# A change to a kernel

A Trainium2 kernel in raw Bass for eight cores. Each change is traced through the code before it is run; then its result is given, and at the end why.

## The inputs

From the reference program:

~~~python
kernel_name = 'mk_recurrent_d1_jaxref_2048_1ffdc4'
~~~

The reference program's inputs, by name, type and shape, before any split over the cores:

~~~text
L0_attn_x: float32 [8, 2048, 2048]
L0_attn_Wqkv: float32 [2048, 6144]
L0_attn_bqkv: float32 [6144]
L0_attn_Wo: float32 [2048, 2048]
L0_attn_bo: float32 [2048]
L0_ffn_router_weight: float32 [16, 2048]
L0_ffn_e_bias: float32 [16]
L0_ffn_w_up: float32 [16, 2048, 1024]
L0_ffn_w_down: float32 [16, 1024, 2048]
L0_ffn_shared_up: float32 [2048, 4096]
L0_ffn_shared_down: float32 [4096, 2048]
~~~

## The kernel

This version passes the check below. Parts that the changes do not touch are left out, as marked.

~~~python
import math
from contextlib import ExitStack
import numpy as np
import concourse.bass as bass
import concourse.mybir as mybir
from concourse.bass_utils import run_bass_kernel_spmd
F32 = mybir.dt.float32
BF16 = mybir.dt.bfloat16
I32 = mybir.dt.int32
AF = mybir.ActivationFunctionType
ALU = mybir.AluOpType
AX = mybir.AxisListType
S = 2048
DM = 2048
NH, HS = 16, 128
NE = 16
IM = 1024
NT = 16
RSQ = 1.0 / math.sqrt(HS)
NIC = 4 * IM // 128
NSLOT = 47
RANK_AT = 37
ONEHOT_AT = 87
class K:
    pass
def declare(nc, ctx):
    k = K()
    k.nc = nc
    def din(name, shape):
        return nc.dram_tensor(name, shape, F32, kind="ExternalInput").ap()
# ... lines 31 to 41 left out
    k.out_d = nc.dram_tensor("out", [S, DM], F32, kind="ExternalOutput").ap()
    k.xn_d = nc.dram_tensor("xn_scr", [S, DM], BF16, kind="Internal").ap()
    k.y_d = nc.dram_tensor("y_scr", [NSLOT * 128, DM], F32, kind="Internal").ap()
    k.o_d = nc.dram_tensor("o_scr", [8, HS, NH, 256], BF16, kind="Internal").ap()
    k.a_d = nc.dram_tensor("a_scr", [8, 128, NIC, 256], BF16, kind="Internal").ap()
    k.rc_d = nc.dram_tensor("routed_scr", [S, DM], F32, kind="Internal").ap()
    def sb(name, shape, dt):
        return ctx.enter_context(nc.sbuf_tensor(name, shape, dt)).ap()
# ... lines 50 to 52 left out
    k.idf = sb("ident_f", [128, 128], F32)
    k.idb = sb("ident_b", [128, 128], BF16)
    k.mask = sb("mask_add", [128, 128], BF16)
    k.ob2 = sb("o_stage", [128, 2, 256], BF16)
    k.rwT = sb("rwT", [128, NT, NE], F32)
    k.bq_cols = sb("bq_cols", [128, 48], F32)
    k.bq_sc = sb("bq_sc", [128, NH], F32)
    k.ebias = sb("ebias_bc", [128, NE], F32)
    k.utri = sb("utri", [128, 128], BF16)
# ... lines 62 to 67 left out
    def ps(name, shape, dt):
        return ctx.enter_context(nc.psum_tensor(name, shape, dt)).ap()
    k.psA = ps("psA", [128, 512], F32)
    k.psB = ps("psB", [128, 512], F32)
    k.psAB = [k.psA, k.psB]
    k.psC = ps("psC", [128, 2048], F32)
    k.psD = ps("psD", [128, 1024], BF16)
    psE = ps("psE", [128, 512], F32)
    k.psE = psE
    k.psO = [psE[:, 0:256], psE[:, 256:512]]
    def view(off, shape, dt):
        n = math.prod(shape[1:]) * (2 if dt == BF16 else 4)
        a = wk[:, off // 2:(off + n) // 2]
        if dt != BF16:
            a = a.bitcast(dt)
        if len(shape) == 3:
            a = a.rearrange("p (a b) -> p a b", b=shape[2])
        if len(shape) == 4:
            a = a.rearrange("p (a b c) -> p a b c", b=shape[2], c=shape[3])
        return a
    k.xb = [view(0, [128, DM], F32), view(8192, [128, DM], F32)]
    k.xn = [view(16384, [128, DM], F32), view(24576, [128, DM], F32)]
# ... lines 90 to 98 left out
    k.A = view(20480, [128, S], BF16)
    k.at = view(24576, [128, NT, 256], BF16)
    k.slab = [view(56448 + c * 4096, [128, NT, 128], BF16) for c in range(3)]
    k.y = view(32768, [128, DM], F32)
# ... lines 103 to 106 left out
    k.aT = view(54272, [128, 8, 128], BF16)
    k.xgT = view(68736, [128, NT, 128], BF16)
# ... lines 109 to 112 left out
    def table(i, n=256):
        return rt[:, i * 256:i * 256 + n]
# ... lines 115 to 137 left out
    k.ab = [view(0, [128, NIC, 256], BF16), xf[:, 24576:32768].rearrange("p (a b) -> p a b", b=256)]
    k.obk = [view(16384 + b * 8192, [128, NH, 256], BF16) for b in range(2)]
    k.xt = [view(32768 + b * 2048, [128, 512], F32) for b in range(3)]
    k.rt = [view(38912 + b * 2048, [128, 512], F32) for b in range(3)]
# ... lines 142 to 145 left out
    def sem(name):
        return ctx.enter_context(nc.semaphore(name))
    k.s_const = sem("s_const")
    k.d_ebias, k.d_bq = sem("d_ebias"), sem("d_bq")
    k.d_rst = [sem("d_rst0"), sem("d_rst1")]
    k.s_bqT, k.s_bqc, k.s_rwTp, k.s_rwT = sem("s_bqT"), sem("s_bqc"), sem("s_rwTp"), sem("s_rwT")
    k.d_x = [sem("d_x0"), sem("d_x1")]
    k.s_ln, k.s_sq, k.s_lnv, k.s_rs, k.s_xn = sem("s_ln"), sem("s_sq"), sem("s_lnv"), sem("s_rs"), sem("s_xn")
    k.s_tx, k.s_xnT, k.s_xt32, k.s_rt = sem("s_tx"), sem("s_xnT"), sem("s_xt32"), sem("s_rt")
    k.s_cst, k.s_lgT, k.s_lg = sem("s_cst"), sem("s_lgT"), sem("s_lg")
    k.s_sig, k.s_r, k.s_rank, k.s_tok, k.s_tab = sem("s_sig"), sem("s_r"), sem("s_rank"), sem("s_tok"), sem("s_tab")
    k.d_xnd = [sem("d_xnd0"), sem("d_xnd1")]
    k.d_xg, k.d_y = [sem("d_xg0"), sem("d_xg1")], [sem("d_y0"), sem("d_y1")]
    k.d_wu, k.d_wd = [sem("d_wu0"), sem("d_wu1")], sem("d_wd")
    k.s_u1, k.s_r1, k.s_a, k.s_d2, k.s_y = sem("s_u1"), sem("s_r1"), sem("s_a"), sem("s_d2"), sem("s_y")
    k.s_tf, k.s_tc = sem("s_tf"), sem("s_tc")
    k.d_su, k.d_as, k.d_rg, k.d_rc = [sem("d_su0"), sem("d_su1")], [sem("d_as0"), sem("d_as1")], [sem("d_rg0"), sem("d_rg1")], sem("d_rc")
    k.s_su, k.s_rl, k.s_sqs, k.s_rg = sem("s_su"), sem("s_rl"), sem("s_sqs"), sem("s_rg")
    k.d_sl, k.d_o = [sem(f"d_sl{c}") for c in range(3)], [sem("d_o0"), sem("d_o1")]
    k.s_qk, k.s_qke, k.s_s, k.s_mx = sem("s_qk"), sem("s_qke"), sem("s_s"), sem("s_mx")
    k.s_exp, k.s_rc, k.s_A, k.s_pv, k.s_O = sem("s_exp"), sem("s_rc"), sem("s_A"), sem("s_pv"), sem("s_O")
    k.d_wq, k.d_ab = [sem("d_wq0"), sem("d_wq1")], [sem("d_ab0"), sem("d_ab1")]
    k.d_Bo, k.d_xt, k.d_rt = sem("d_Bo"), [sem(f"d_xt{b}") for b in range(3)], [sem(f"d_rt{b}") for b in range(3)]
    k.d_out = [sem(f"d_out{b}") for b in range(3)]
    k.s_fP, k.s_fS, k.s_p, k.s_t, k.s_gl, k.s_pg, k.s_ob = (
        sem("s_fP"), sem("s_fS"), sem("s_p"), sem("s_t"), sem("s_gl"), sem("s_pg"), sem("s_ob"))
    return k
def groups(i):
    return [(r0, min(8, i + 1 - r0)) for r0 in range(0, i + 1, 8)]
def places(n):
    for c in range(12):
        if c % 2 == 1:
            yield c
    for i in range(NT + 1):
        yield 12 + 2 * i
        if i >= 4:
            yield 13 + 2 * i
def place_parts():
    table, p = {}, 0
    for n in range(NH):
        for w in places(n):
            if (n, w) >= (0, 12 + 2 * 8) and p < NSLOT * 11:
                table[n, w] = (p // 11, p % 11)
                p += 1
    assert p == NSLOT * 11, p
    return table
PARTS = place_parts()
def count_transposes():
    no = {}
    for n in range(NH):
        for w in range(12 + 2 * (NT + 1)):
            i = (w - 12) // 2
            if (n, w) in PARTS:
                slot, j = PARTS[n, w]
                if j < 2:
                    no["x", slot, j] = len(no)
                if j == 6:
                    no["a", slot] = len(no)
            if w >= 12:
                if i == 0:
                    no["v", n, w - 12] = len(no)
                elif w % 2 == 0 or i - 1 >= 8:
                    no["p", n, i - 1, w % 2] = len(no)
    return no
T_NO = count_transposes()
def last_group(n, i):
    return T_NO["p", n, i, len(groups(i)) - 1]
def prog_pool(k, g):
    r_tok, r_w, r_y = [g.alloc_register(x) for x in ("r_tok", "r_w", "r_y")]
    g.reg_mov(r_tok, S - 1)
    g.reg_mov(r_w, NE * IM - 1)
    g.reg_mov(r_y, NSLOT * 128 - 1)
    g.memset(k.idf, 0.0).then_inc(k.s_const, 1)
    g.memset(k.idb, 0.0).then_inc(k.s_const, 1)
    g.memset(k.mask, 0.0).then_inc(k.s_const, 1)
    g.memset(k.utri, 1.0).then_inc(k.s_const, 1)
    g.memset(k.ones, 1.0).then_inc(k.s_const, 1)
    def iota(out, pattern, base, mult):
        g.iota(out, pattern=pattern, base=base, channel_multiplier=mult,
               allow_small_or_imprecise_dtypes=True).then_inc(k.s_const, 1)
    iota(k.eidxm, [[1, NE]], -99, 0)
    iota(k.gidxm, [[1, 4]], -99, 0)
    iota(k.iop, [[1, 128]], 0, 0)
    iota(k.ios, [[1, NSLOT]], 0, 0)
    iota(k.tokid, [[128, NT]], 0, 1)
    iota(k.iu, [[128, NT]], 0, 1)
# ... lines 232 to 248 left out
    def load_slab(n, c):
        if n > 0:
            g.wait_ge(k.s_qk, (n - 1) * 12 + 4 * (c + 1))
            g.wait_ge(k.d_sl[c], 32 * n)
        col = ((c + 2) % 3) * DM + n * 128
        src = k.wqkv_d[:, col:col + 128].rearrange("(ht p) c2 -> p ht c2", p=128)
        for h in range(2):
            g.dma_start(k.slab[c][:, h * 8:h * 8 + 8, :], src[:, h * 8:h * 8 + 8, :]).then_inc(k.d_sl[c], 16)
    def gather_rows(s):
        if s >= 2:
            g.wait_ge(k.s_tf, T_NO["x", s - 2, 1] + 1)
            g.wait_ge(k.d_xg[s % 2], 16 * (s // 2))
        g.indirect_dma_start(out=k.xg[s % 2], out_offset=None, in_=k.xn_d,
                             in_offset=bass.IndirectOffsetOnAxis(ap=k.tok[:, s:s + 1], axis=0),
                             bounds_check=r_tok, oob_is_err=False).then_inc(k.d_xg[s % 2], 16)
    up_rows = k.wup_d.rearrange("e (h two) c -> (e h) (two c)", two=2)
    dn_rows = k.wdn_d.rearrange("e i h -> (e i) h")
    def gather_up(s, h):
        if s > 0:
            g.wait_ge(k.s_u1, 4 * (s - 1) + 3 + h)
        for cc in range(4 * h, 4 * h + 4):
            g.indirect_dma_start(out=k.wU[:, cc, :], out_offset=None, in_=up_rows,
                                 in_offset=bass.IndirectOffsetOnAxis(ap=k.idx[:, s, cc:cc + 1], axis=0),
                                 bounds_check=r_w, oob_is_err=False).then_inc(k.d_wu[h], 16)
    def gather_down(s):
        if s > 0:
            g.wait_ge(k.s_d2, 4 * s)
        for ii in range(8):
            g.indirect_dma_start(out=k.wD[:, ii, :], out_offset=None, in_=dn_rows,
                                 in_offset=bass.IndirectOffsetOnAxis(ap=k.idx[:, s, ii:ii + 1], axis=0),
                                 bounds_check=r_w, oob_is_err=False).then_inc(k.d_wd, 16)
    def slot_loads(s, j):
        if j == 1 and s + 2 < NSLOT:
            gather_rows(s + 2)
        if s + 1 < NSLOT:
            if j == 4:
                gather_up(s + 1, 0)
            if j == 5:
                gather_up(s + 1, 1)
            if j == 10:
                gather_down(s + 1)
    for n in range(NH):
        for w in range(12 + 2 * (NT + 1)):
            if n == 0 and w == 12:
                g.wait_ge(k.s_tab, 1)
                g.wait_ge(k.d_xnd[0], 16 * 8)
                g.wait_ge(k.d_xnd[1], 16 * 8)
# ... lines 296 to 303 left out
            if (n, w) in PARTS:
                slot_loads(*PARTS[n, w])
    g.wait_ge(k.s_d2, 4 * NSLOT)
    def load_su(q):
        if q >= 2:
            g.wait_ge(k.s_su, 8 * (q - 1))
            g.wait_ge(k.d_su[q % 2], 16 * (q // 2))
        src = k.shup_d[:, q * 256:q * 256 + 256].rearrange("(ht p) c -> p ht c", p=128)
        g.dma_start(k.su[q % 2], src).then_inc(k.d_su[q % 2], 16)
    def load_wq(hq, part):
        rows = k.shdn_d if part < 4 else k.wo_d
        r0 = part % 4 * 1024
        src = rows[r0:r0 + 1024, hq * 512:hq * 512 + 512].rearrange("(a p) c -> p a c", p=128)
        g.dma_start(k.wq[hq % 2][:, part * 8:part * 8 + 8, :], src).then_inc(k.d_wq[hq % 2], 16)
    def load_block(q):
        g.dma_start(k.ab[q % 2], k.a_d[q % 8]).then_inc(k.d_ab[q % 2], 16)
        g.dma_start(k.obk[q % 2], k.o_d[q % 8]).then_inc(k.d_ab[q % 2], 16)
    load_su(0)
    load_su(1)
    g.wait_ge(k.s_y, 4 * NSLOT)
    g.wait_ge(k.s_O, NH * 8)
    for b in range(2):
        g.wait_ge(k.d_o[b], 16 * NH * 4)
        g.wait_ge(k.d_y[b], 16 * NSLOT)
    for q in range(NT):
        for c in range(2):
# ... lines 330 to 333 left out
            g.indirect_dma_start(out=k.rg[c], out_offset=None, in_=k.y_d,
                                 in_offset=bass.IndirectOffsetOnAxis(ap=k.pos_i[:, c, q:q + 1], axis=0),
                                 bounds_check=r_y, oob_is_err=False).then_inc(k.d_rg[c], 16)
        if q + 2 < NT:
            load_su(q + 2)
# ... lines 339 to 360 left out
def prog_sp(k, s):
# ... lines 362 to 367 left out
    for tt in range(NT):
        if tt >= 2:
            s.wait_ge(k.s_xn, tt - 1)
        s.dma_start(k.xb[tt % 2], k.x_d[tt * 128:(tt + 1) * 128, :]).then_inc(k.d_x[tt % 2], 16)
    def store_y(slot, h):
        s.wait_ge(k.s_y, 4 * slot + 2 * h + 2)
        s.dma_start(k.y_d[slot * 128:(slot + 1) * 128, h * 1024:h * 1024 + 1024],
                    k.y[:, h * 1024:h * 1024 + 1024]).then_inc(k.d_y[h], 16)
    for n in range(NH):
        for w in range(12 + 2 * (NT + 1)):
            if (n, w) in PARTS and PARTS[n, w][1] in (8, 10):
                slot, j = PARTS[n, w]
                store_y(slot, (j - 8) // 2)
            if w > 16 and w % 4 == 1:
                p = (w - 17) // 4
                P = n * 8 + p
                s.wait_ge(k.s_O, P + 1)
                s.dma_start(k.o_d[p, :, n, :],
                            k.ob2[:, P % 2, :]).then_inc(k.d_o[P % 2], 16)
    s.wait_ge(k.s_O, NH * 8)
    s.wait_ge(k.s_tc, len(T_NO))
    s.dma_start(k.Bo, k.bo_d.rearrange("(o n) -> o n", o=1).partition_broadcast(128)).then_inc(k.d_Bo, 16)
    for ic in range(NIC):
        s.wait_ge(k.s_sqs, 4 * (ic + 1))
        s.dma_start(k.a_d[:, :, ic, :].rearrange("b p t -> p b t"),
                    k.ast[ic % 2].rearrange("p (b t) -> p b t", t=256)).then_inc(k.d_as[ic % 2], 16)
        if ic % 2 == 1:
# ... lines 395 to 398 left out
    for j in range(66):
        if j < 64:
            b, r0, c0 = j % 3, (j % 16) * 128, (j // 16) * 512
            if j >= 3:
                s.wait_ge(k.s_ob, j - 2)
                s.wait_ge(k.d_xt[b], 16 * (j // 3))
                s.wait_ge(k.d_rt[b], 16 * (j // 3))
            s.dma_start(k.xt[b], k.x_d[r0:r0 + 128, c0:c0 + 512]).then_inc(k.d_xt[b], 16)
            s.dma_start(k.rt[b], k.rc_d[r0:r0 + 128, c0:c0 + 512]).then_inc(k.d_rt[b], 16)
        if j >= 2:
            i = j - 2
            b, r0, c0 = i % 3, (i % 16) * 128, (i // 16) * 512
            s.wait_ge(k.s_ob, i + 1)
            s.dma_start(k.out_d[r0:r0 + 128, c0:c0 + 512], k.ot[b]).then_inc(k.d_out[b], 16)
    s.wait_ge(k.d_out[0], 16 * 22)
    s.wait_ge(k.d_out[1], 16 * 21)
    s.wait_ge(k.d_out[2], 16 * 21)
def prog_pe(k, t):
    t.wait_ge(k.s_const, 16)
    t.wait_ge(k.d_bq, 16)
    t.transpose(k.psA[:, 0:48], k.bstage, k.idf[0:48, 0:48]).then_inc(k.s_bqT, 1)
    for ht in range(NT):
        t.wait_ge(k.d_rst[ht % 2], 16 * (ht // 2 + 1))
        if ht > 0:
            t.wait_ge(k.s_rwT, ht)
        t.transpose(k.psB[:, 0:16], k.rst[:, ht % 2, :], k.idf[0:16, 0:16]).then_inc(k.s_rwTp, 1)
    t.wait_ge(k.s_bqc, 1)
    t.wait_ge(k.s_rwT, NT)
    for tp in range(8):
        t.wait_ge(k.s_xn, 2 * tp + 2)
        for ht in range(NT):
# ... lines 430 to 435 left out
            t.wait_ge(k.s_xt32, i + 1)
            if ht == 0 and tp > 0:
                t.wait_ge(k.s_cst, 2 * tp)
            t.matmul(k.psA[0:16, 0:256], k.rwT[:, ht, :], k.xt32[ht % 2],
                     start=(ht == 0), stop=(ht == NT - 1)).then_inc(k.s_rt, 1)
        for j in range(2):
            t.wait_ge(k.s_cst, 2 * tp + j + 1)
            if tp + j > 0:
                t.wait_ge(k.s_lg, 2 * tp + j)
            t.transpose(k.psB[:, 0:16], k.cstage, k.idf[0:16, 0:16]).then_inc(k.s_lgT, 1)
    def ranks():
        t.wait_ge(k.s_r, RANK_AT)
        t.wait_ge(k.s_lg, NT)
        t.wait_ge(k.s_cst, NT)
        t.matmul(k.psA[:, 0:256], k.utri, k.T[14].bitcast(BF16)[:, 0:256], start=True, stop=True)
        t.matmul(k.psB[:, 0:256], k.ones, k.T[14].bitcast(BF16)[:, 0:256], start=True, stop=True).then_inc(k.s_rank, 1)
    def token_table():
        t.wait_ge(k.s_r, ONEHOT_AT)
        for c in range(2):
            for tt in range(NT):
                mm = t.matmul(k.psE[:, 0:NSLOT], k.ohA[c][:, tt, :], k.ohB[c][:, tt, :],
                              start=(c + tt == 0), stop=(c == 1 and tt == NT - 1))
        mm.then_inc(k.s_tok, 1)
    def to_bank(no, blocks):
        if no > 0:
            t.wait_ge(k.s_tc, no)
        for b, block in enumerate(blocks):
            mm = t.transpose(k.psD[:, b * 128:b * 128 + 128], block, k.idb)
        mm.then_inc(k.s_tf, 1)
    def slot_part(s, j):
        if j < 2:
            t.wait_ge(k.d_xg[s % 2], 16 * (s // 2 + 1))
            rows = k.xg[s % 2].rearrange("p (cc q par) -> p cc par q", par=2, q=128)
            to_bank(T_NO["x", s, j], [rows[:, b // 2, b % 2, :] for b in range(8 * j, 8 * j + 8)])
        elif j < 6:
            c, h = (j - 2) // 2, j % 2
            if j == 2:
                t.wait_ge(k.s_tc, T_NO["x", s, 1] + 1)
                if s == 0:
                    t.wait_ge(k.s_tab, 1)
            if s > 0 and h == 0:
                t.wait_ge(k.s_y, 4 * s - 1 + c)
            t.wait_ge(k.d_wu[h], 64 * (s + 1))
            for b in range(8 * h, 8 * h + 8):
                mm = t.matmul(k.psAB[c], k.xgT[:, b, :],
                              k.wU[:, b // 2, b % 2 * 1024 + c * 512:b % 2 * 1024 + c * 512 + 512],
                              start=(b == 0), stop=(b == NT - 1))
            mm.then_inc(k.s_u1, 1)
        elif j == 6:
            t.wait_ge(k.s_a, 2 * (s + 1))
            to_bank(T_NO["a", s], [k.a[:, b * 128:b * 128 + 128] for b in range(8)])
        else:
            c = j - 7
            t.wait_ge(k.s_tc, T_NO["a", s] + 1)
            t.wait_ge(k.d_wd, 128 * (s + 1))
            if c >= 2:
                t.wait_ge(k.s_y, 4 * s + c - 1)
            for ii in range(8):
                mm = t.matmul(k.psAB[c % 2], k.aT[:, ii, :], k.wD[:, ii, c * 512:c * 512 + 512],
                              start=(ii == 0), stop=(ii == 7))
            mm.then_inc(k.s_d2, 1)
    t.wait_ge(k.s_xnT, 128)
    t.wait_ge(k.s_xt32, 128)
    for n in range(NH):
        for c in range(12):
            if c % 4 == 0:
                t.wait_ge(k.d_sl[c // 4], 32 * (n + 1))
            if c >= 4:
                t.wait_ge(k.s_qke, n * 12 + c - 3)
            elif n > 0:
                t.wait_ge(k.s_exp, n * NT)
            for ht in range(NT):
                mm = t.matmul(k.psC[:, c % 4 * 512:c % 4 * 512 + 512], k.slab[c // 4][:, ht, :],
                              k.xnT[:, ht, c % 4 * 512:c % 4 * 512 + 512], start=(ht == 0), stop=(ht == NT - 1))
            mm.then_inc(k.s_qk, 1)
            if n == 0 and c == 5:
                ranks()
            if (n, c) in PARTS:
                slot_part(*PARTS[n, c])
        if n == 0:
            token_table()
        for i in range(NT + 1):
            if i < NT:
                if i == 0:
                    t.wait_ge(k.s_qke, n * 12 + 12)
                else:
                    t.wait_ge(k.s_exp, n * NT + i)
                for b in range(i // 4 + 1):
                    w = min(512, (i + 1) * 128 - b * 512)
                    t.matmul(k.psC[:, b * 512:b * 512 + w], k.q[:, i * 128:i * 128 + 128],
                             k.kk[:, b * 512:b * 512 + w], start=True, stop=(b < i // 4))
                t.matmul(k.psC[:, i * 128:i * 128 + 128], k.idb, k.mask, start=False, stop=True).then_inc(k.s_s, 1)
            for g in range(2):
                if (n, 12 + 2 * i + g) in PARTS:
                    slot_part(*PARTS[n, 12 + 2 * i + g])
                if i == 0:
                    t.wait_ge(k.s_qke, n * 12 + 4)
                    to_bank(T_NO["v", n, g], [k.A[:, (g * 8 + b) * 128:(g * 8 + b) * 128 + 128] for b in range(8)])
                elif g < len(groups(i - 1)):
                    r0, nb = groups(i - 1)[g]
                    t.wait_ge(k.s_A, n * NT + i)
                    to_bank(T_NO["p", n, i - 1, g], [k.A[:, (r0 + b) * 128:(r0 + b) * 128 + 128] for b in range(nb)])
            if i >= 2 and i % 2 == 0:
                p = i // 2 - 1
                P = n * 8 + p
                if P == 0:
                    t.wait_ge(k.s_tab, 1)
                if P >= 2:
                    t.wait_ge(k.s_O, P - 1)
                t.wait_ge(k.s_tc, last_group(n, i - 1) + 1)
                for kb in range(2 * p + 1):
                    t.matmul(k.psO[P % 2], k.v[:, kb, :], k.at[:, kb, :], start=(kb == 0), stop=False)
                t.matmul(k.psO[P % 2][:, 128:256], k.v[:, 2 * p + 1, :], k.at[:, 2 * p + 1, 128:256],
                         start=False, stop=True).then_inc(k.s_pv, 1)
    t.wait_ge(k.s_exp, NH * NT)
    for ic in range(NIC):
        q = ic // 2
        t.wait_ge(k.d_su[q % 2], 16 * (q // 2 + 1))
        for tc in range(4):
            i = ic * 4 + tc
            if i >= 4:
                t.wait_ge(k.s_rl, i - 3)
            for ht in range(NT):
                mm = t.matmul(k.psC[:, tc * 512:tc * 512 + 512], k.su[q % 2][:, ht, ic % 2 * 128:ic % 2 * 128 + 128],
                              k.xnT[:, ht, tc * 512:tc * 512 + 512], start=(ht == 0), stop=(ht == NT - 1))
            mm.then_inc(k.s_su, 1)
    t.wait_ge(k.s_rl, 4 * NIC)
    for j in range(64):
# ... lines 564 to 571 left out
        for n in range(NH):
            mm = t.matmul(psP, k.obk[q % 2][:, n, t0:t0 + 128], k.wq[hq % 2][:, NIC + n, :],
                          start=(n == 0), stop=(n == NH - 1))
        mm.then_inc(k.s_fP, 1)
        if j >= 2:
            t.wait_ge(k.s_t, j - 1)
        psS = k.psC[:, j % 2 * 512:j % 2 * 512 + 512]
        for ic in range(NIC):
            mm = t.matmul(psS, k.ab[q % 2][:, ic, t0:t0 + 128], k.wq[hq % 2][:, ic, :],
                          start=(ic == 0), stop=(ic == NIC - 1))
        mm.then_inc(k.s_fS, 1)
def prog_act(k, a):
    st = k.st
    for tp in range(8):
        for j in range(2):
# ... lines 587 to 595 left out
            if tp > 0:
                a.wait_ge(k.s_tx, 16 * tp)
                a.wait_ge(k.d_xnd[j], 16 * tp)
            a.activation(k.xn[j], k.xb[j], AF.Identity, bias=st[:, o + 4:o + 5],
                         scale=st[:, o + 3:o + 4]).then_inc(k.s_xn, 1)
        for ht in range(NT):
# ... lines 602 to 605 left out
            a.activation(k.xt32[ht % 2], k.psC[:, (ht % 4) * 512:(ht % 4) * 512 + 256],
                         AF.Identity).then_inc(k.s_xt32, 1)
    a.wait_ge(k.s_lg, NT)
    a.activation(k.T[0], k.logits.rearrange("p a b -> p (a b)"), AF.Sigmoid).then_inc(k.s_sig, 1)
    def slot_part(s, j):
        if j < 2:
            a.wait_ge(k.s_tf, T_NO["x", s, j] + 1)
            if s > 0:
                a.wait_ge(k.s_u1, 4 * s)
            a.activation(k.xgT[:, j * 8:j * 8 + 8, :].rearrange("p a b -> p (a b)"), k.psD,
                         AF.Identity).then_inc(k.s_tc, 1)
        if j in (3, 5):
            c = (j - 3) // 2
            a.wait_ge(k.s_u1, 4 * s + 2 * c + 2)
            if s + c > 0:
                a.wait_ge(k.s_a, 2 * s + c)
            a.activation(k.r, k.psAB[c], AF.Relu).then_inc(k.s_r1, 1)
        if j >= 7:
            c = j - 7
            a.wait_ge(k.s_d2, 4 * s + c + 1)
            if s > 0:
                a.wait_ge(k.d_y[c // 2], 16 * s)
            a.activation(k.y[:, c * 512:c * 512 + 512], k.psAB[c % 2], AF.Identity).then_inc(k.s_y, 1)
    a.wait_ge(k.s_bqc, 2)
    a.wait_ge(k.d_xnd[0], 16 * 8)
    a.wait_ge(k.d_xnd[1], 16 * 8)
    for n in range(NH):
        for c in range(12):
            tc = slice(c % 4 * 512, c % 4 * 512 + 512)
            a.wait_ge(k.s_qk, n * 12 + c + 1)
            if c == 0 and n > 0:
                a.wait_ge(k.s_tf, last_group(n - 1, NT - 1) + 1)
            if c < 4:
                a.activation(k.A[:, tc], k.psC[:, tc], AF.Identity).then_inc(k.s_qke, 1)
            elif c < 8:
                a.activation(k.q[:, tc], k.psC[:, tc], AF.Identity, bias=k.bq_sc[:, n:n + 1],
                             scale=RSQ).then_inc(k.s_qke, 1)
            else:
                a.activation(k.kk[:, tc], k.psC[:, tc], AF.Identity,
                             bias=k.bq_cols[:, 16 + n:17 + n]).then_inc(k.s_qke, 1)
            if (n, c) in PARTS:
                slot_part(*PARTS[n, c])
        for i in range(NT + 1):
            if (n, 12 + 2 * i) in PARTS:
                slot_part(*PARTS[n, 12 + 2 * i])
            if i < NT:
                e = n * NT + i
                a.wait_ge(k.s_mx, e + 1)
                if e > 0:
                    a.wait_ge(k.s_A, e)
                a.activation(k.expS[:, 0:(i + 1) * 128], k.psC[:, 0:(i + 1) * 128], AF.Exp, bias=st[:, 10:11],
                             accum_out=st[:, 12 + i % 2:13 + i % 2]).then_inc(k.s_exp, 1)
            if (n, 13 + 2 * i) in PARTS:
                slot_part(*PARTS[n, 13 + 2 * i])
            if i >= 2 and i % 2 == 0:
                P = n * 8 + i // 2 - 1
                a.wait_ge(k.s_pv, P + 1)
                if P >= 2:
                    a.wait_ge(k.d_o[P % 2], 16 * (P // 2))
                a.activation(k.ob2[:, P % 2, :], k.psO[P % 2], AF.Identity,
                             bias=k.bq_cols[:, 32 + n:33 + n]).then_inc(k.s_O, 1)
    a.wait_ge(k.d_y[0], 16 * NSLOT)
    a.wait_ge(k.d_y[1], 16 * NSLOT)
    for i in range(4 * NIC):
        tc = i % 4
        a.wait_ge(k.s_su, i + 1)
        if i >= 4:
# ... lines 673 to 677 left out
def route(k, v):
    n = 0
    T = k.T
    def t3(x):
        return x.rearrange("p (t e) -> p t e", e=NE)
    def t4(x):
        return x.rearrange("p (t g e) -> p t g e", g=4, e=4)
    def g3(x):
        return x[:, 0:64].rearrange("p (t g) -> p t g", g=4)
    def across(x, like):
        return x.unsqueeze(2).to_broadcast(list(like.shape))
    def down(x, like):
        return x.unsqueeze(1).to_broadcast(list(like.shape))
    def after():
        if n > 0:
            v.wait_ge(k.s_r, n)
    def done(ins):
        nonlocal n
        n += 1
        ins.then_inc(k.s_r, 1)
    def tt_(out, a, b, op):
        after()
        done(v.tensor_tensor(out, a, b, op=op))
    def ts_(out, a, s1, s2, op0, **kw):
        after()
        done(v.tensor_scalar(out, a, s1, s2, op0=op0, **kw))
    def red(out, a, op):
        after()
        done(v.tensor_reduce(out, a, axis=AX.X, op=op))
    def stt(out, a, sc, b, op0, op1):
        after()
        done(v.scalar_tensor_tensor(out, a, sc, b, op0=op0, op1=op1))
    def copy(out, a):
        after()
        done(v.tensor_copy(out, a))
    def first_max(hit, vec, idxm, m, tmp, like):
        red(m, vec, ALU.max)
        tt_(tmp, vec, across(m, like), ALU.is_ge)
        tt_(tmp, tmp, down(idxm, like), ALU.mult)
        red(m, tmp, ALU.min)
        tt_(hit, down(idxm, like), across(m, like), ALU.is_equal)
# ... lines 719 to 737 left out
    both = T[14].bitcast(BF16)[:, 0:256]
# ... lines 739 to 766 left out
    done(v.tensor_tensor_scan(end, one, slots, 0.0, op0=ALU.mult, op1=ALU.add))
# ... lines 768 to 798 left out
    after()
    v.tensor_copy(k.tok, k.psE[:, 0:NSLOT]).then_inc(k.s_tab, 1)
def prog_dve(k, v):
    st = k.st
    v.wait_ge(k.s_bqT, 1)
    v.tensor_copy(k.bq_cols, k.psA[:, 0:48]).then_inc(k.s_bqc, 1)
    v.wait_ge(k.s_bqc, 1)
    v.tensor_scalar(k.bq_sc, k.bq_cols[:, 0:16], RSQ, None, op0=ALU.mult).then_inc(k.s_bqc, 1)
    for ht in range(NT):
        v.wait_ge(k.s_rwTp, ht + 1)
        v.tensor_copy(k.rwT[:, ht, :], k.psB[:, 0:16]).then_inc(k.s_rwT, 1)
    for tp in range(8):
        for j in range(2):
# ... lines 812 to 814 left out
            v.wait_ge(k.d_x[j], 16 * (tp + 1))
            v.reduce_sum(st[:, o:o + 1], k.xb[j], axis=AX.X, negate=True).then_inc(k.s_ln, 1)
            v.wait_ge(k.s_ln, n + 1)
            v.tensor_scalar(st[:, o:o + 1], st[:, o:o + 1], 1.0 / DM, None, op0=ALU.mult).then_inc(k.s_ln, 1)
# ... lines 819 to 834 left out
        for j in range(2):
            if tp + j > 0:
                v.wait_ge(k.s_lgT, 2 * tp + j)
            v.tensor_copy(k.cstage, k.psA[0:16, j * 128:j * 128 + 128]).then_inc(k.s_cst, 1)
            v.wait_ge(k.s_lgT, 2 * tp + j + 1)
            v.tensor_copy(k.logits[:, tp * 2 + j, :], k.psB[:, 0:16]).then_inc(k.s_lg, 1)
    v.wait_ge(k.d_ebias, 16)
    v.wait_ge(k.s_const, 16)
    route(k, v)
    def slot_part(s, j):
        if j in (3, 5):
            c = (j - 3) // 2
            v.wait_ge(k.s_r1, 2 * s + c + 1)
            if s > 0:
                v.wait_ge(k.s_tf, T_NO["a", s - 1] + 1)
            v.tensor_tensor(k.a[:, c * 512:c * 512 + 512], k.r, k.r, op=ALU.mult).then_inc(k.s_a, 1)
        if j == 6:
            v.wait_ge(k.s_tf, T_NO["a", s] + 1)
            if s > 0:
                v.wait_ge(k.s_d2, 4 * s)
            v.tensor_copy(k.aT.rearrange("p a b -> p (a b)"), k.psD).then_inc(k.s_tc, 1)
    for n in range(NH):
        for c in range(12):
            if (n, c) in PARTS:
                slot_part(*PARTS[n, c])
        for i in range(NT + 1):
            e = n * NT + i
            if i < NT:
                v.wait_ge(k.s_s, e + 1)
                if e > 0:
                    v.wait_ge(k.s_exp, e)
                v.tensor_reduce(st[:, 10:11], k.psC[:, 0:(i + 1) * 128], axis=AX.X, op=ALU.max,
                                negate=True).then_inc(k.s_mx, 1)
            for g in range(2):
                if (n, 12 + 2 * i + g) in PARTS:
                    slot_part(*PARTS[n, 12 + 2 * i + g])
                if i == 0:
                    v.wait_ge(k.s_tf, T_NO["v", n, g] + 1)
                    if n > 0:
                        v.wait_ge(k.s_pv, n * 8)
                    v.tensor_copy(k.v[:, g * 8:g * 8 + 8, :].rearrange("p a b -> p (a b)"), k.psD).then_inc(k.s_tc, 1)
                elif g < len(groups(i - 1)):
                    r0, nb = groups(i - 1)[g]
                    P = n * 8 + (i - 1) // 2
                    v.wait_ge(k.s_tf, T_NO["p", n, i - 1, g] + 1)
                    if P > 0:
                        v.wait_ge(k.s_pv, P)
                    h = (i - 1) % 2 * 128
                    v.tensor_copy(k.at[:, r0:r0 + nb, h:h + 128],
                                  k.psD[:, 0:nb * 128].rearrange("p (a b) -> p a b", b=128)).then_inc(k.s_tc, 1)
            if i < NT:
                v.wait_ge(k.s_exp, e + 1)
                v.reciprocal(st[:, 14:15], st[:, 12 + i % 2:13 + i % 2]).then_inc(k.s_rc, 1)
                v.wait_ge(k.s_rc, e + 1)
                v.wait_ge(k.s_tf, (last_group(n, i - 1) if i > 0 else T_NO["v", n, 1]) + 1)
                v.tensor_scalar(k.A[:, 0:(i + 1) * 128], k.expS[:, 0:(i + 1) * 128], st[:, 14:15], None,
                                op0=ALU.mult).then_inc(k.s_A, 1)
    v.wait_ge(k.s_d2, 4 * NSLOT)
    v.wait_ge(k.s_pv, NH * 8)
    for ic in range(NIC):
        for tc in range(4):
# ... lines 896 to 901 left out
            if tc == 1:
# ... lines 903 to 905 left out
                if c == 0:
                    if tt > 0:
                        v.wait_ge(k.d_rc, 16 * tt)
                    v.tensor_scalar(k.rc, k.rg[c], w, None, op0=ALU.mult).then_inc(k.s_rg, 1)
                else:
                    v.wait_ge(k.s_rg, ic)
                    v.scalar_tensor_tensor(k.rc, k.rg[c], w, k.rc, op0=ALU.mult, op1=ALU.add).then_inc(k.s_rg, 1)
# ... lines 913 to 915 left out
    def gate(j):
        v.wait_ge(k.s_gl, j + 1)
        v.tensor_tensor(k.p[j % 2], k.p[j % 2], k.t[j % 2], op=ALU.mult).then_inc(k.s_pg, 1)
        v.wait_ge(k.s_pg, j + 1)
        v.wait_ge(k.d_xt[j % 3], 16 * (j // 3 + 1))
        if j >= 3:
            v.wait_ge(k.d_out[j % 3], 16 * (j // 3))
        v.tensor_tensor(k.ot[j % 3], k.p[j % 2], k.xt[j % 3], op=ALU.add).then_inc(k.s_ob, 1)
# ... lines 924 to 942 left out
        def _(t):
            prog_pe(k, t)
        @blk.scalar
        def _(a):
            prog_act(k, a)
        @blk.vector
        def _(v):
            prog_dve(k, v)
        @blk.gpsimd
        def _(g):
            prog_pool(k, g)
        @blk.sync
        def _(s):
            prog_sp(k, s)
# ... lines 957 to 978 left out
~~~

## The check

Each version is built for the chip and then run in the instruction-level simulator with its race detector on. The run must end, and the outputs must be finite and agree with the reference within bounds. A version can fail by a data race, a semaphore race, a deadlock, NaN or inf, wrong values, a read of memory that it has not written, or a refusal by the build. The simulator fills memory that was never written with NaN and refuses most reads of bytes that still belong to an earlier tile.

## Change 1, to the kernel above

~~~diff
--- before.py
+++ after.py
@@ -74,7 +74,9 @@
     k.psD = ps("psD", [128, 1024], BF16)
     psE = ps("psE", [128, 512], F32)
     k.psE = psE
-    k.psO = [psE[:, 0:256], psE[:, 256:512]]
+    k.psO = psE[:, 0:256]
+    k.psT = [k.psD, psE.bitcast(BF16)]
+    k.psABT = [k.psA.bitcast(BF16), k.psB.bitcast(BF16)]
     def view(off, shape, dt):
         n = math.prod(shape[1:]) * (2 if dt == BF16 else 4)
         a = wk[:, off // 2:(off + n) // 2]
@@ -158,7 +160,8 @@
     k.d_xg, k.d_y = [sem("d_xg0"), sem("d_xg1")], [sem("d_y0"), sem("d_y1")]
     k.d_wu, k.d_wd = [sem("d_wu0"), sem("d_wu1")], sem("d_wd")
     k.s_u1, k.s_r1, k.s_a, k.s_d2, k.s_y = sem("s_u1"), sem("s_r1"), sem("s_a"), sem("s_d2"), sem("s_y")
-    k.s_tf, k.s_tc = sem("s_tf"), sem("s_tc")
+    k.s_xt, k.s_xe, k.s_aT, k.s_ae = sem("s_xt"), sem("s_xe"), sem("s_aT"), sem("s_ae")
+    k.s_tf, k.s_tc = [sem("s_tf0"), sem("s_tf1")], [sem("s_tc0"), sem("s_tc1")]
     k.d_su, k.d_as, k.d_rg, k.d_rc = [sem("d_su0"), sem("d_su1")], [sem("d_as0"), sem("d_as1")], [sem("d_rg0"), sem("d_rg1")], sem("d_rc")
     k.s_su, k.s_rl, k.s_sqs, k.s_rg = sem("s_su"), sem("s_rl"), sem("s_sqs"), sem("s_rg")
     k.d_sl, k.d_o = [sem(f"d_sl{c}") for c in range(3)], [sem("d_o0"), sem("d_o1")]
@@ -190,26 +193,10 @@
     assert p == NSLOT * 11, p
     return table
 PARTS = place_parts()
-def count_transposes():
-    no = {}
-    for n in range(NH):
-        for w in range(12 + 2 * (NT + 1)):
-            i = (w - 12) // 2
-            if (n, w) in PARTS:
-                slot, j = PARTS[n, w]
-                if j < 2:
-                    no["x", slot, j] = len(no)
-                if j == 6:
-                    no["a", slot] = len(no)
-            if w >= 12:
-                if i == 0:
-                    no["v", n, w - 12] = len(no)
-                elif w % 2 == 0 or i - 1 >= 8:
-                    no["p", n, i - 1, w % 2] = len(no)
-    return no
-T_NO = count_transposes()
-def last_group(n, i):
-    return T_NO["p", n, i, len(groups(i)) - 1]
+def t_no(n, i, g):
+    return n * 17 + i + 1 if g == 0 else n * 9 + max(i - 7, 0)
+def last_of(i):
+    return 1 if i >= 8 or i < 0 else 0
 def prog_pool(k, g):
     r_tok, r_w, r_y = [g.alloc_register(x) for x in ("r_tok", "r_w", "r_y")]
     g.reg_mov(r_tok, S - 1)
@@ -256,7 +243,7 @@
             g.dma_start(k.slab[c][:, h * 8:h * 8 + 8, :], src[:, h * 8:h * 8 + 8, :]).then_inc(k.d_sl[c], 16)
     def gather_rows(s):
         if s >= 2:
-            g.wait_ge(k.s_tf, T_NO["x", s - 2, 1] + 1)
+            g.wait_ge(k.s_xt, 2 * (s - 1))
             g.wait_ge(k.d_xg[s % 2], 16 * (s // 2))
         g.indirect_dma_start(out=k.xg[s % 2], out_offset=None, in_=k.xn_d,
                              in_offset=bass.IndirectOffsetOnAxis(ap=k.tok[:, s:s + 1], axis=0),
@@ -378,14 +365,14 @@
             if (n, w) in PARTS and PARTS[n, w][1] in (8, 10):
                 slot, j = PARTS[n, w]
                 store_y(slot, (j - 8) // 2)
-            if w > 16 and w % 4 == 1:
+            if w >= 19 and w % 4 == 3 or w == 45:
                 p = (w - 17) // 4
                 P = n * 8 + p
                 s.wait_ge(k.s_O, P + 1)
                 s.dma_start(k.o_d[p, :, n, :],
                             k.ob2[:, P % 2, :]).then_inc(k.d_o[P % 2], 16)
     s.wait_ge(k.s_O, NH * 8)
-    s.wait_ge(k.s_tc, len(T_NO))
+    s.wait_ge(k.s_y, 4 * NSLOT)
     s.dma_start(k.Bo, k.bo_d.rearrange("(o n) -> o n", o=1).partition_broadcast(128)).then_inc(k.d_Bo, 16)
     for ic in range(NIC):
         s.wait_ge(k.s_sqs, 4 * (ic + 1))
@@ -456,25 +443,22 @@
                 mm = t.matmul(k.psE[:, 0:NSLOT], k.ohA[c][:, tt, :], k.ohB[c][:, tt, :],
                               start=(c + tt == 0), stop=(c == 1 and tt == NT - 1))
         mm.then_inc(k.s_tok, 1)
-    def to_bank(no, blocks):
-        if no > 0:
-            t.wait_ge(k.s_tc, no)
+    def to_bank(bank, blocks, done):
         for b, block in enumerate(blocks):
-            mm = t.transpose(k.psD[:, b * 128:b * 128 + 128], block, k.idb)
-        mm.then_inc(k.s_tf, 1)
+            mm = t.transpose(bank[:, b * 128:b * 128 + 128], block, k.idb)
+        mm.then_inc(done, 1)
     def slot_part(s, j):
         if j < 2:
             t.wait_ge(k.d_xg[s % 2], 16 * (s // 2 + 1))
+            if s == 0:
+                t.wait_ge(k.s_tab, 1)
+            else:
+                t.wait_ge(k.s_y, 4 * s - 1 + j)
             rows = k.xg[s % 2].rearrange("p (cc q par) -> p cc par q", par=2, q=128)
-            to_bank(T_NO["x", s, j], [rows[:, b // 2, b % 2, :] for b in range(8 * j, 8 * j + 8)])
+            to_bank(k.psABT[j], [rows[:, b // 2, b % 2, :] for b in range(8 * j, 8 * j + 8)], k.s_xt)
         elif j < 6:
             c, h = (j - 2) // 2, j % 2
-            if j == 2:
-                t.wait_ge(k.s_tc, T_NO["x", s, 1] + 1)
-                if s == 0:
-                    t.wait_ge(k.s_tab, 1)
-            if s > 0 and h == 0:
-                t.wait_ge(k.s_y, 4 * s - 1 + c)
+            t.wait_ge(k.s_xe, 2 * s + 2)
             t.wait_ge(k.d_wu[h], 64 * (s + 1))
             for b in range(8 * h, 8 * h + 8):
                 mm = t.matmul(k.psAB[c], k.xgT[:, b, :],
@@ -483,10 +467,10 @@
             mm.then_inc(k.s_u1, 1)
         elif j == 6:
             t.wait_ge(k.s_a, 2 * (s + 1))
-            to_bank(T_NO["a", s], [k.a[:, b * 128:b * 128 + 128] for b in range(8)])
+            to_bank(k.psABT[1], [k.a[:, b * 128:b * 128 + 128] for b in range(8)], k.s_aT)
         else:
             c = j - 7
-            t.wait_ge(k.s_tc, T_NO["a", s] + 1)
+            t.wait_ge(k.s_ae, s + 1)
             t.wait_ge(k.d_wd, 128 * (s + 1))
             if c >= 2:
                 t.wait_ge(k.s_y, 4 * s + c - 1)
@@ -494,6 +478,31 @@
                 mm = t.matmul(k.psAB[c % 2], k.aT[:, ii, :], k.wD[:, ii, c * 512:c * 512 + 512],
                               start=(ii == 0), stop=(ii == 7))
             mm.then_inc(k.s_d2, 1)
+    def transposes(n, i, g):
+        no = t_no(n, i, g)
+        if no > 0:
+            t.wait_ge(k.s_tc[g], no)
+        if g == 1 and n * 8 + max(i // 2, 0) > 0:
+            t.wait_ge(k.s_O, n * 8 + max(i // 2, 0))
+        if i < 0:
+            if n == 0 and g == 1:
+                t.wait_ge(k.s_tab, 1)
+            t.wait_ge(k.s_qke, n * 12 + 4)
+            r0, nb = 8 * g, 8
+        else:
+            t.wait_ge(k.s_A, n * NT + i + 1)
+            r0, nb = groups(i)[g]
+        to_bank(k.psT[g], [k.A[:, (r0 + b) * 128:(r0 + b) * 128 + 128] for b in range(nb)], k.s_tf[g])
+    def product(n, p):
+        P = n * 8 + p
+        if P > 0:
+            t.wait_ge(k.s_O, P)
+        t.wait_ge(k.s_tc[0], t_no(n, 2 * p + 1, 0) + 1)
+        t.wait_ge(k.s_tc[1], t_no(n, 2 * p + 1 if p >= 4 else -1, 1) + 1)
+        for kb in range(2 * p + 1):
+            t.matmul(k.psO, k.v[:, kb, :], k.at[:, kb, :], start=(kb == 0), stop=False)
+        t.matmul(k.psO[:, 128:256], k.v[:, 2 * p + 1, :], k.at[:, 2 * p + 1, 128:256],
+                 start=False, stop=True).then_inc(k.s_pv, 1)
     t.wait_ge(k.s_xnT, 128)
     t.wait_ge(k.s_xt32, 128)
     for n in range(NH):
@@ -525,28 +534,14 @@
                     t.matmul(k.psC[:, b * 512:b * 512 + w], k.q[:, i * 128:i * 128 + 128],
                              k.kk[:, b * 512:b * 512 + w], start=True, stop=(b < i // 4))
                 t.matmul(k.psC[:, i * 128:i * 128 + 128], k.idb, k.mask, start=False, stop=True).then_inc(k.s_s, 1)
-            for g in range(2):
-                if (n, 12 + 2 * i + g) in PARTS:
-                    slot_part(*PARTS[n, 12 + 2 * i + g])
-                if i == 0:
-                    t.wait_ge(k.s_qke, n * 12 + 4)
-                    to_bank(T_NO["v", n, g], [k.A[:, (g * 8 + b) * 128:(g * 8 + b) * 128 + 128] for b in range(8)])
-                elif g < len(groups(i - 1)):
-                    r0, nb = groups(i - 1)[g]
-                    t.wait_ge(k.s_A, n * NT + i)
-                    to_bank(T_NO["p", n, i - 1, g], [k.A[:, (r0 + b) * 128:(r0 + b) * 128 + 128] for b in range(nb)])
-            if i >= 2 and i % 2 == 0:
-                p = i // 2 - 1
-                P = n * 8 + p
-                if P == 0:
-                    t.wait_ge(k.s_tab, 1)
-                if P >= 2:
-                    t.wait_ge(k.s_O, P - 1)
-                t.wait_ge(k.s_tc, last_group(n, i - 1) + 1)
-                for kb in range(2 * p + 1):
-                    t.matmul(k.psO[P % 2], k.v[:, kb, :], k.at[:, kb, :], start=(kb == 0), stop=False)
-                t.matmul(k.psO[P % 2][:, 128:256], k.v[:, 2 * p + 1, :], k.at[:, 2 * p + 1, 128:256],
-                         start=False, stop=True).then_inc(k.s_pv, 1)
+            if i >= 3 and i % 2 == 1:
+                product(n, (i - 3) // 2)
+            for h in range(2):
+                if (n, 12 + 2 * i + h) in PARTS:
+                    slot_part(*PARTS[n, 12 + 2 * i + h])
+                if h <= last_of(i - 1):
+                    transposes(n, i - 1, h)
+        product(n, 7)
     t.wait_ge(k.s_exp, NH * NT)
     for ic in range(NIC):
         q = ic // 2
@@ -609,11 +604,11 @@
     a.activation(k.T[0], k.logits.rearrange("p a b -> p (a b)"), AF.Sigmoid).then_inc(k.s_sig, 1)
     def slot_part(s, j):
         if j < 2:
-            a.wait_ge(k.s_tf, T_NO["x", s, j] + 1)
+            a.wait_ge(k.s_xt, 2 * s + j + 1)
             if s > 0:
                 a.wait_ge(k.s_u1, 4 * s)
-            a.activation(k.xgT[:, j * 8:j * 8 + 8, :].rearrange("p a b -> p (a b)"), k.psD,
-                         AF.Identity).then_inc(k.s_tc, 1)
+            a.activation(k.xgT[:, j * 8:j * 8 + 8, :].rearrange("p a b -> p (a b)"), k.psABT[j],
+                         AF.Identity).then_inc(k.s_xe, 1)
         if j in (3, 5):
             c = (j - 3) // 2
             a.wait_ge(k.s_u1, 4 * s + 2 * c + 2)
@@ -626,6 +621,12 @@
             if s > 0:
                 a.wait_ge(k.d_y[c // 2], 16 * s)
             a.activation(k.y[:, c * 512:c * 512 + 512], k.psAB[c % 2], AF.Identity).then_inc(k.s_y, 1)
+    def heads_out(n, p):
+        P = n * 8 + p
+        a.wait_ge(k.s_pv, P + 1)
+        if P >= 2:
+            a.wait_ge(k.d_o[P % 2], 16 * (P // 2))
+        a.activation(k.ob2[:, P % 2, :], k.psO, AF.Identity, bias=k.bq_cols[:, 32 + n:33 + n]).then_inc(k.s_O, 1)
     a.wait_ge(k.s_bqc, 2)
     a.wait_ge(k.d_xnd[0], 16 * 8)
     a.wait_ge(k.d_xnd[1], 16 * 8)
@@ -634,7 +635,7 @@
             tc = slice(c % 4 * 512, c % 4 * 512 + 512)
             a.wait_ge(k.s_qk, n * 12 + c + 1)
             if c == 0 and n > 0:
-                a.wait_ge(k.s_tf, last_group(n - 1, NT - 1) + 1)
+                a.wait_ge(k.s_tf[1], t_no(n - 1, NT - 1, 1) + 1)
             if c < 4:
                 a.activation(k.A[:, tc], k.psC[:, tc], AF.Identity).then_inc(k.s_qke, 1)
             elif c < 8:
@@ -646,6 +647,8 @@
             if (n, c) in PARTS:
                 slot_part(*PARTS[n, c])
         for i in range(NT + 1):
+            if i >= 3 and i % 2 == 1:
+                heads_out(n, (i - 3) // 2)
             if (n, 12 + 2 * i) in PARTS:
                 slot_part(*PARTS[n, 12 + 2 * i])
             if i < NT:
@@ -657,13 +660,7 @@
                              accum_out=st[:, 12 + i % 2:13 + i % 2]).then_inc(k.s_exp, 1)
             if (n, 13 + 2 * i) in PARTS:
                 slot_part(*PARTS[n, 13 + 2 * i])
-            if i >= 2 and i % 2 == 0:
-                P = n * 8 + i // 2 - 1
-                a.wait_ge(k.s_pv, P + 1)
-                if P >= 2:
-                    a.wait_ge(k.d_o[P % 2], 16 * (P // 2))
-                a.activation(k.ob2[:, P % 2, :], k.psO[P % 2], AF.Identity,
-                             bias=k.bq_cols[:, 32 + n:33 + n]).then_inc(k.s_O, 1)
+        heads_out(n, 7)
     a.wait_ge(k.d_y[0], 16 * NSLOT)
     a.wait_ge(k.d_y[1], 16 * NSLOT)
     for i in range(4 * NIC):
@@ -846,13 +843,27 @@
             c = (j - 3) // 2
             v.wait_ge(k.s_r1, 2 * s + c + 1)
             if s > 0:
-                v.wait_ge(k.s_tf, T_NO["a", s - 1] + 1)
+                v.wait_ge(k.s_aT, s)
             v.tensor_tensor(k.a[:, c * 512:c * 512 + 512], k.r, k.r, op=ALU.mult).then_inc(k.s_a, 1)
         if j == 6:
-            v.wait_ge(k.s_tf, T_NO["a", s] + 1)
+            v.wait_ge(k.s_aT, s + 1)
             if s > 0:
                 v.wait_ge(k.s_d2, 4 * s)
-            v.tensor_copy(k.aT.rearrange("p a b -> p (a b)"), k.psD).then_inc(k.s_tc, 1)
+            v.tensor_copy(k.aT.rearrange("p a b -> p (a b)"), k.psABT[1]).then_inc(k.s_ae, 1)
+    def transposed(n, i, g):
+        v.wait_ge(k.s_tf[g], t_no(n, i, g) + 1)
+        if i < 0:
+            if n > 0:
+                v.wait_ge(k.s_pv, n * 8)
+            v.tensor_copy(k.v[:, g * 8:g * 8 + 8, :].rearrange("p a b -> p (a b)"), k.psT[g]).then_inc(k.s_tc[g], 1)
+        else:
+            r0, nb = groups(i)[g]
+            P = n * 8 + i // 2
+            if P > 0:
+                v.wait_ge(k.s_pv, P)
+            c = i % 2 * 128
+            v.tensor_copy(k.at[:, r0:r0 + nb, c:c + 128],
+                          k.psT[g][:, 0:nb * 128].rearrange("p (a b) -> p a b", b=128)).then_inc(k.s_tc[g], 1)
     for n in range(NH):
         for c in range(12):
             if (n, c) in PARTS:
@@ -865,28 +876,17 @@
                     v.wait_ge(k.s_exp, e)
                 v.tensor_reduce(st[:, 10:11], k.psC[:, 0:(i + 1) * 128], axis=AX.X, op=ALU.max,
                                 negate=True).then_inc(k.s_mx, 1)
-            for g in range(2):
-                if (n, 12 + 2 * i + g) in PARTS:
-                    slot_part(*PARTS[n, 12 + 2 * i + g])
-                if i == 0:
-                    v.wait_ge(k.s_tf, T_NO["v", n, g] + 1)
-                    if n > 0:
-                        v.wait_ge(k.s_pv, n * 8)
-                    v.tensor_copy(k.v[:, g * 8:g * 8 + 8, :].rearrange("p a b -> p (a b)"), k.psD).then_inc(k.s_tc, 1)
-                elif g < len(groups(i - 1)):
-                    r0, nb = groups(i - 1)[g]
-                    P = n * 8 + (i - 1) // 2
-                    v.wait_ge(k.s_tf, T_NO["p", n, i - 1, g] + 1)
-                    if P > 0:
-                        v.wait_ge(k.s_pv, P)
-                    h = (i - 1) % 2 * 128
-                    v.tensor_copy(k.at[:, r0:r0 + nb, h:h + 128],
-                                  k.psD[:, 0:nb * 128].rearrange("p (a b) -> p a b", b=128)).then_inc(k.s_tc, 1)
+            for h in range(2):
+                if (n, 12 + 2 * i + h) in PARTS:
+                    slot_part(*PARTS[n, 12 + 2 * i + h])
+                if h <= last_of(i - 1):
+                    transposed(n, i - 1, h)
             if i < NT:
                 v.wait_ge(k.s_exp, e + 1)
                 v.reciprocal(st[:, 14:15], st[:, 12 + i % 2:13 + i % 2]).then_inc(k.s_rc, 1)
                 v.wait_ge(k.s_rc, e + 1)
-                v.wait_ge(k.s_tf, (last_group(n, i - 1) if i > 0 else T_NO["v", n, 1]) + 1)
+                g = last_of(i - 1)
+                v.wait_ge(k.s_tf[g], t_no(n, i - 1, g) + 1)
                 v.tensor_scalar(k.A[:, 0:(i + 1) * 128], k.expS[:, 0:(i + 1) * 128], st[:, 14:15], None,
                                 op0=ALU.mult).then_inc(k.s_A, 1)
     v.wait_ge(k.s_d2, 4 * NSLOT)
~~~

### Trace

1. The hunks in order.
   - `declare`: `psO` shrinks to `psE[:, 0:256]`. `psT` becomes `psD` plus a BF16 view of `psE`, and `psABT` gives BF16 views of `psA`/`psB`.
   - Semaphores: `s_xt`, `s_xe`, `s_aT`, `s_ae` are added, and `s_tf`/`s_tc` become pairs.
   - Counting: `T_NO` is replaced by `t_no` and `last_of`.
   - Pool: `gather_rows` waits on `s_xt`.
   - SP: the `o_d` stores move to w = 19, 23, ..., 43, 45, and the wait before `Bo` becomes `s_y`.
   - PE: `to_bank` takes a bank. Slot transposes go to `psABT`. `transposes` and `product` are new, and the product runs at odd i.
   - ACT: the `xgT` source changes, and `heads_out` runs at odd i and after the loop.
   - DVE: `aT` comes from `psABT[1]`, and `transposed` replaces the inline copies.

2. Counts. For g = 0, `n * 17 + i + 1` gives 0 at (0,-1), 16 at (0,15), 17 at (1,-1): 17 groups a head. For g = 1, `n * 9 + max(i - 7, 0)` gives 0 at (0,-1), 1 at (0,8), 8 at (0,15), 9 at (1,-1): 9 groups. The loops issue g = 1 only where `h <= last_of(i - 1)`, that is rows -1 and 8..15, nine in all. Numbers and issue agree on PE and DVE.

3. `psE` now holds both `psO` and the second transpose bank, one 2 KiB bank. Can a transpose overwrite a product that ACT has not read? `transposes(n, 8, 1)` is issued at i = 9 after `product(n, 3)`, and waits for `s_O` at n*8 + 4, met only by `heads_out(n, 3)`. Row 9 waits for the same count. Row 14 at i = 15 waits for n*8 + 7, which is product 6, issued earlier in that trip. Row 15 also needs n*8 + 7. Row -1 of head n needs n*8, the previous head's product 7. No unread product is overwritten.

4. Conversely, can a product overwrite transposes that DVE has not copied? `product(n, p)` waits for `s_tc[1]` at `t_no(n, 2*p+1, 1) + 1` if p >= 4, else n*9 + 1. At i = 2p+3 the newest g = 1 group issued is row 2p+1 (or -1 for p < 4), exactly the one waited for. `product(n, 7)` follows row 15 and waits for n*9 + 9. So PE, DVE and ACT take turns on the bank, which also rules out the bank collision the Trainium skill warns of under PSUM.

5. Accumulation bits. The Trainium skill states that a 2-byte transpose clears the bank's written bits. Could one fall inside an open group? All product matmuls are consecutive on PE with `start=(kb == 0)` over 256 columns; the last adds onto 128:256, already written. The token table in `psE` finishes before `transposes(0, -1, 1)`, which waits for `s_tab`. No group is open there.

6. `psA`/`psB`, slot s. x part 0 into `psA` waits for `s_y >= 4s - 1`, so c = 2, the last `psA` reader, is done; part 1 into `psB` waits for 4s, so c = 3 is done. For s = 0 both wait for `s_tab`, after the route that used both banks. The up matmuls wait for `s_xe >= 2s + 2`, both ACT copies. The up group of c = 0 spans parts 2 and 3, c = 1 spans 4 and 5; the other work between them uses `psC`, `psD`, `psE`, so the bits survive. Part 6 into `psB` waits for `s_a >= 2s + 2`, after DVE's square, which waits for ACT's relu of `psB`. Down waits for `s_ae >= s + 1`, then c = 2, 3 wait for `s_y` 4s + 1 and 4s + 2. Every reuse follows the reader.

7. SBUF targets. `xgT` keeps `s_u1 >= 4s`. `k.a` waits for `s_aT >= s`, the transposes of slot s-1. `aT` keeps `s_d2 >= 4s`. `xg` reuse at s waits for `s_xt` 2(s-1) = 2(s-2) + 2, both transposes of slot s-2. `at` for row i waits for `s_pv >= n*8 + i//2`: row 2 of head 0 waits for 1, product 0, issued on PE at i = 3 before row 2's transposes. `k.v` waits for n*8.

8. `k.A`. DVE's normalise at i waits for the last group of row i-1: i = 0 gives `s_tf[1] >= n*9 + 1`, i = 8 gives `s_tf[0] >= n*17 + 8 + 1 - 0`, to be checked: `t_no(n,7,0)` is n*17 + 8, plus one is n*17 + 9, the ninth group (rows -1..7). Correct. ACT's next head waits for `s_tf[1]` at (n-1)*9 + 9. Group 0 precedes on PE, whose matmuls complete in program order per the Trainium skill.

9. Deadlock, head stream at odd i. PE scores need exp i-1; product needs copies of row i-2, which DVE made in trip i-1, and the previous `s_O`, two trips back. ACT's `heads_out` precedes its part and exp(i), and needs only that product. DVE's max(i) needs scores only. PE row i-1 then needs `s_A` of trip i-1 and, for g = 1, that `heads_out`. No cycle. At the head's end ACT's `heads_out(n, 7)` needs `product(n, 7)`, which needs DVE's row 15 copies, made in trip 16 before any later wait.

10. Deadlock, slot parts. Each engine does part h = 1 after transposes 0 on both PE and DVE, in the same order. ACT's part 13 + 2i follows exp(i), whose `s_mx` precedes DVE's parts of that trip and whose `s_A` belongs to trip i-1. PE waits such as `s_xe`, `s_ae`, `s_y` name earlier parts. No part waits on a later one.

11. SP. `(w - 17) // 4` gives 0 at 19, 6 at 43, 7 at 45: eight stores a head. ACT produces p at w = 18 + 4p, and 7 after w = 45. `heads_out` P waits for the store of P-2: p = 7 needs the store at 39. Stores of y at the same w come first and need only ACT parts at or before that w; a part at 45 precedes `heads_out(n, 7)`. No cycle. Before `Bo`, `s_O >= 128` implies the last product, hence all `s_tc`; `s_y >= 188` implies all `s_xe` and `s_ae`. That covers what `len(T_NO)` covered.

12. Legality. The transposes write BF16 from BF16, 128-column blocks at 256-byte offsets, eight filling one bank; the `nb` blocks read are those written. Readers are ACT and DVE, one PSUM input each. Each new semaphore has one incrementing engine. `prog_pool`, `prog_dve` and others are partly left out; no printed line still uses `T_NO`, `last_group` or the scalar `s_tf`.

13. Forecast: nothing found fails. The riskiest new access is the g = 1 transpose into the bank of `psO`, closed by `t.wait_ge(k.s_O, n * 8 + max(i // 2, 0))` and, the other way, by the `s_tc[1]` wait in `product`. The remaining doubt lies in unprinted lines and the BF16 view of PSUM.

Verdict before the run: it passes the check (chance of passing: 88 in 100).

### Result

The version passed the check. It also gave the right result on a Trainium2 chip.

## Why change 1 passed

A near version failed with a data race:

~~~text
PsumBankConflict: PSUM bank conflict (core 0): DVE READ(psE) and the earlier PE WRITE(psE) both use PSUM bank 7, partitions 0-31, and nothing orders them: the earlier instruction is PE instruction #661 and engine DVE is only synchronized with PE instructions through #643.
Prior Instruction I-1059 :  PE Matmult out=[dt.bfloat16@psE_set+896:[[1024, 128], [1, 128]]] in=[dt.bfloat16@ident_b_set:[[128, 128], [1, 128]], dt.bfloat16@wk_sb_set+12160:[[36864, 128], [1, 128]]] start_tensor_calc=True stop_tensor_calc=True is_transpose=True tile_size=(128, 128) tile_position=(0, 0)  update:S[s_tf1]++1
[cut]
~~~

From that version to this one:

~~~diff
--- before.py
+++ after.py
@@ -486,4 +486,6 @@
             t.wait_ge(k.s_O, n * 8 + max(i // 2, 0))
         if i < 0:
+            if n == 0 and g == 1:
+                t.wait_ge(k.s_tab, 1)
             t.wait_ge(k.s_qke, n * 12 + 4)
             r0, nb = 8 * g, 8
@@ -494,7 +496,5 @@
     def product(n, p):
         P = n * 8 + p
-        if P == 0:
-            t.wait_ge(k.s_tab, 1)
-        else:
+        if P > 0:
             t.wait_ge(k.s_O, P)
         t.wait_ge(k.s_tc[0], t_no(n, 2 * p + 1, 0) + 1)
~~~

The easiest place to break is the token table in `psE`. `token_table` writes `k.psE[:, 0:NSLOT]`, and DVE reads it with `v.tensor_copy(k.tok, k.psE[:, 0:NSLOT])`, which raises `s_tab`. Previously the next writer of that bank was the first product, guarded by `if P == 0: t.wait_ge(k.s_tab, 1)`. Now `transposes(0, -1, 1)` writes it first, at i = 0. Its other waits do not cover the copy: both counts are 0, and `s_qke` speaks only of ACT's projections.

The near version kept the `s_tab` wait in `product`, too late. Its message reports DVE's read of `psE` against a PE transpose that raises `s_tf1`, with DVE synchronized only through PE #643. The repair only moves a wait for `s_tab`, so the DVE read that it orders is the `k.tok` copy or an earlier one, and that copy is DVE's one printed read of `psE` up to there. The numbers agree: after the last token-table matmul come 2 score matmuls and 16 transposes, and 643 + 18 = 661. Offset 896 is the last block of eight. This version moves the wait to the g = 1 transposes. The first product of head 0 is then covered through `s_tc[1]`.

The rule comes from the message: two engines in one bank and partitions need an order. The PSUM page says such a collision is a hardware error. The near version on a chip: not run.

The trace in hindsight. The forecast was right. Step 5 decided it: `transposes(0, -1, 1)` waits for `s_tab`. It raised this for accumulation bits and did not name DVE's `k.tok` copy, and step 13 ranked the `s_O` line as the riskiest closure instead.

Step 9 is false in three places. `heads_out` "needs only that product": for P >= 2 it also waits on `k.d_o[P % 2]`, which step 11 then uses. "DVE's max(i) needs scores only": for e > 0 it also waits for `s_exp` at e. The previous `s_O` is "two trips back" only for p >= 1: at i = 3 it comes from the previous head's `heads_out(n - 1, 7)`, and head 0 has no such wait. All these waits name earlier work, so no cycle follows.

The result settles the BF16 views of PSUM and the left-out lines that step 12 noted.

To carry over. When a PSUM bank gains a new writer, find the first write in issue order after each earlier user's last read, and check that the wait for that read stands before this write, not before a later one.
